# A change to a kernel

A Trainium2 kernel in Tile for eight cores. Each change is traced through the code before it is run; then its result is given, and at the end why.

## The inputs

From the reference program:

~~~python
kernel_name = 'mk_seq_postln_d1_jaxref_r4_f234b4'
~~~

The reference program's inputs, by name, type and shape, before any split over the cores:

~~~text
L0_attn_x: bfloat16 [16, 1024, 256]
L0_attn_W_in: bfloat16 [1024, 256]
L0_attn_b_in: bfloat16 [1024]
L0_attn_W_conv: bfloat16 [512, 1, 4]
L0_attn_b_conv: bfloat16 [512]
L0_attn_W_x: bfloat16 [544, 512]
L0_attn_b_x: bfloat16 [544]
L0_attn_W_out: bfloat16 [256, 512]
L0_attn_b_out: bfloat16 [256]
L0_attn_A_log: bfloat16 [512, 16]
L0_attn_D: bfloat16 [512]
L0_ffn_cn_w1: bfloat16 [256, 256]
L0_ffn_cn_b1: bfloat16 [256]
L0_ffn_cn_w2: bfloat16 [256, 128]
L0_ffn_cn_b2: bfloat16 [128]
L0_ffn_cn_w3: bfloat16 [128, 64]
L0_ffn_cn_b3: bfloat16 [64]
L0_ffn_cn_w4: bfloat16 [64, 1]
L0_ffn_cn_b4: bfloat16 [1]
L0_ffn_gc_w1: bfloat16 [256, 128]
L0_ffn_gc_b1: bfloat16 [128]
L0_ffn_gc_w2: bfloat16 [128, 64]
L0_ffn_gc_b2: bfloat16 [64]
L0_ffn_gc_w3: bfloat16 [64, 1]
L0_ffn_gc_b3: bfloat16 [1]
L0_ffn_adaptive_range: bfloat16 [1]
~~~

## The kernel

This version passes the check below. Parts that the changes do not touch are left out, as marked.

~~~python
from contextlib import contextmanager
import concourse.bass as bass
from concourse import mybir
from concourse.alu_op_type import AluOpType as ALU
from concourse.kernels.custom_comms.mesh import tile_mesh_allgather_device
from concourse.libnrt import PhysicalAddress, get_dma_mask_from_physical, logical_to_physical_core_id
from concourse.masks import make_identity
AF = mybir.ActivationFunctionType
F32, BF = mybir.dt.float32, mybir.dt.bfloat16
MANUAL = {mybir.EngineType.Activation, mybir.EngineType.PE, mybir.EngineType.DVE, mybir.EngineType.Pool}
GROUPS = [list(range(8))]
L, NH = 1024, 512
EPS = 1e-5
BASE = 0.1
LN_EXP = "natural_log_exp_and_others"
POOL_LAG = 3.9
PE_SPARE = 1.1
def input_shard_spec():
    return {"L0_attn_x": (("core_a", "core_b", "hbm"), None, None)}
def kernel(tc, ins, outs):
    nc = tc.nc
    with (
# ... lines 23 to 25 left out
        tc.tile_pool(name="dram", bufs=1, space=bass.MemoryType.DRAM) as dp,
# ... lines 27 to 33 left out
    def __init__(self, eng, dur, prio, after, fn, bank=False):
        self.eng, self.dur, self.prio, self.after, self.fn, self.bank = eng, dur, prio, after, fn, bank
        self.start = self.end = self.user = self.slot = None
class Plan:
    def __init__(self, banks):
        self.busy, self.held = {}, [[] for _ in range(banks)]
    def fit(self, eng, t, dur):
        for a, b in self.busy.get(eng, []):
            if t + dur <= a + 1e-9:
                break
            t = max(t, b)
        return t
# ... lines 46 to 77 left out
def in_order(ops, banks):
# ... lines 79 to 87 left out
    while queue:
# ... lines 89 to 96 left out
        if not queue[c]:
            del queue[c]
    return sorted(ops, key=lambda op: op.start)
class Kernel:
    def __init__(self, tc, ins, out, cp, sp, wp, dp, psB, psY, psM):
        self.tc, self.nc, self.ins, self.out = tc, tc.nc, ins, out
        self.cp, self.sp, self.wp, self.dp = cp, sp, wp, dp
        self.psB, self.psY, self.psM = psB, psY, psM
        self.wide = True
        self.flip = 0
    def bank(self):
        if self.wide:
            self.flip += 1
            if self.flip % 2:
                return self.psB.tile([128, L], F32, name="b", tag="b")[:, 0:NH]
        return self.psM.tile([128, NH], F32, name="m", tag="m")[:]
    def pm(self, p=128, w=NH):
        return self.bank()[:p, :w]
    def pt(self):
        if self.wide:
            self.flip += 1
            if self.flip % 2:
                return self.psB.tile([128, 2 * L], BF, name="bt", tag="b")[:, 0:L]
        return self.psM.tile([128, L], BF, name="mt", tag="m")[:]
    def ln_exp(self):
        self.nc.scalar.preload_act_table_set(LN_EXP)
    def I(self, k):
        return self.ins["L0_attn_" + k] if ("L0_attn_" + k) in self.ins else self.ins["L0_ffn_" + k]
    def load(self):
        nc, cp, sp, I = self.nc, self.cp, self.sp, self.I
        x, W = I("x"), I("W_in")
        self.xn = [[sp.tile([128, 4, 256], BF, name="xn", tag="yg", bufs=5) for _ in range(2)] for _ in range(2)]
        self.wnat = sp.tile([128, 8, 256], BF, name="wnat", tag="x1", bufs=1)
        ld = lambda q, o, i: q.dma_start(out=o, in_=i)
        blk = lambda a: a.rearrange("(b p) f -> p b f", p=128)
        S, A, G = nc.sync, nc.scalar, nc.gpsimd
        self.wconv = cp.tile([128, 4, 4], BF, name="wconv")
        self.browA = cp.tile([16, 128], BF, name="browA")
        self.browB = cp.tile([16, 128], BF, name="browB")
        self.wxn = sp.tile([128, 4, 512], BF, name="wxn", tag="st", bufs=1)
        self.wxn2 = self.wp.tile([32, 512], BF, name="wxn2", tag="u", bufs=2)
        self.alog = cp.tile([128, 4, 16], BF, name="alog")
        self.bB = cp.tile([1, 16], BF, name="bB")
        self.bC = cp.tile([16, 1], BF, name="bC")
# ... lines 141 to 153 left out
        self.bc_at = {"b_in": 0, "b_conv": 8, "b_x": 12}
        nc.vector.memset(self.browB[:], 0.0)
        r = 0
        for name, n in (("D", 4), ("b_out", 2), ("cn_b1", 2), ("cn_b2", 1), ("gc_b1", 1)):
# ... lines 158 to 167 left out
        self.won = sp.tile([128, 2, 512], BF, name="won", tag="yg", bufs=5)
        ld(S, self.won[:], blk(I("W_out")[:, :]))
        self.w1 = cp.tile([128, 2, 256], BF, name="w1")
        ld(S, self.w1[:], blk(I("cn_w1")[:, :]))
        self.b1r = cp.tile([128, 128], BF, name="b1r")
        G.memset(self.b1r[:], 0.0)
        ld(S, self.b1r[0:2, :], row(I("cn_b1")[:]))
        self.w2 = cp.tile([128, 2, 128], BF, name="w2")
        ld(S, self.w2[:], blk(I("cn_w2")[:, :]))
        self.w3 = cp.tile([128, 128], BF, name="w3")
        G.memset(self.w3[:, 64:128], 0.0)
        ld(S, self.w3[:, 0:64], I("cn_w3")[:, :])
        self.w4 = cp.tile([64, 2], BF, name="w4")
        ld(S, self.w4[:, 0:1], I("cn_w4")[:, :])
        ld(S, self.w4[:, 1:2], I("gc_w3")[:, :])
        self.g1 = cp.tile([128, 2, 128], BF, name="g1")
        ld(S, self.g1[:], blk(I("gc_w1")[:, :]))
        self.g2 = cp.tile([128, 64], BF, name="g2")
        ld(S, self.g2[:], I("gc_w2")[:, :])
        self.scal = cp.tile([128, 3], BF, name="scal")
        for i, k in enumerate(("cn_b4", "gc_b3", "adaptive_range")):
            ld(S, self.scal[:, i:i + 1], I(k)[None, :].to_broadcast([128, 1]))
    def setup_early(self):
        nc, cp = self.nc, self.cp
        self.ident = cp.tile([128, 128], BF, name="ident")
        make_identity(nc, self.ident[:])
        self.xT = []
        for s in range(2):
            self.xT.append(cp.tile([128, 2, L], BF, name=f"xT{s}"))
        self.wi = cp.tile([128, 2, 512], BF, name="wi")
        self.wr = cp.tile([128, 2, 512], BF, name="wr")
        self.wx = cp.tile([128, 4, 544], BF, name="wx")
        self.wo = cp.tile([128, 4, 256], BF, name="wo")
        self.bcol = cp.tile([128, 32], F32, name="bcol")
        self.one1 = cp.tile([1, 128], BF, name="one1")
        nc.vector.memset(self.one1[:], 1.0)
        self.eps = cp.tile([128, 1], F32, name="eps")
        nc.vector.memset(self.eps[:], EPS)
        self.carry = cp.tile([128, 64], F32, name="carry")
    def copy(self, eng, out, in_):
        if eng is self.nc.scalar:
            eng.activation(out, in_, AF.Copy)
        else:
            eng.tensor_copy(out, in_)
    def make_bcol(self, src, at):
        p = self.pt()
        self.nc.tensor.transpose(p[:, 0:16], src[:], self.ident[:16, :16])
        self.nc.vector.tensor_copy(self.bcol[:, at:at + 16], p[:, 0:16])
    def bc(self, name, i=0, p=128):
        c = self.bc_at[name] + i
        return self.bcol[:p, c:c + 1]
    def make_xT(self, s, h, eng):
        nc = self.nc
        def issue():
            p = self.pt()
            for k in range(2):
                for b in range(4):
                    c = k * NH + b * 128
                    nc.tensor.transpose(p[:, c:c + 128], self.xn[s][h][:, b, k * 128:(k + 1) * 128], self.ident[:])
            return p
        self.mm(issue, lambda p: self.copy(eng, self.xT[s][:, :, h * NH:(h + 1) * NH], p.rearrange("p (k t) -> p k t", k=2)), pe=0.53)
    def setup_w(self, dst, b0, eng):
        nc = self.nc
        p = self.pt()
        for k in range(2):
            for d in range(4):
                c = k * 512 + d * 128
                nc.tensor.transpose(p[:, c:c + 128], self.wnat[:, b0 + d, k * 128:(k + 1) * 128], self.ident[:])
        self.copy(eng, dst[:].rearrange("p a b -> p (a b)"), p)
    def setup_conv(self, d):
        nc = self.nc
        if d == 0:
            self.dgw = self.cp.tile([128, 4, 4, 128], BF, name="dgw")
        for tap in range(4):
            (nc.vector if d < 3 else nc.gpsimd).tensor_scalar(out=self.dgw[:, d, tap, :], in0=self.ident[:], scalar1=self.wconv[:, d, tap:tap + 1], scalar2=None, op0=ALU.mult)
    def setup_wx2(self, eng):
        nc = self.nc
        p = self.pt()
        for k in range(4):
            nc.tensor.transpose(p[:, k * 32:(k + 1) * 32], self.wxn2[:, k * 128:(k + 1) * 128], self.ident[:32, :32])
        self.copy(eng, self.wx[:, :, 512:544], p[:, 0:128].rearrange("p (a b) -> p a b", a=4))
    def setup_wx_first(self, eng):
        nc = self.nc
        p = self.pt()
        for k in range(4):
            nc.tensor.transpose(p[:, k * 128:(k + 1) * 128], self.wxn[:, 0, k * 128:(k + 1) * 128], self.ident[:])
        self.copy(eng, self.wx[:, :, 0:128], p[:, 0:512].rearrange("p (a b) -> p a b", a=4))
    def setup_wx_rest(self, eng):
        nc = self.nc
        for k2 in range(2):
            p = self.pt()
            for j in range(2):
                for o in range(1, 4):
                    c = j * 384 + (o - 1) * 128
                    nc.tensor.transpose(p[:, c:c + 128], self.wxn[:, o, (2 * k2 + j) * 128:(2 * k2 + j + 1) * 128], self.ident[:])
            self.copy(eng, self.wx[:, 2 * k2:2 * k2 + 2, 128:512], p[:, 0:768].rearrange("p (a b) -> p a b", a=2))
    def setup_A(self):
        nc, cp = self.nc, self.cp
        ea = cp.tile([128, 64], F32, name="ea")
        nc.scalar.activation(ea[:], self.alog[:].rearrange("p a b -> p (a b)"), AF.Exp)
        self.negA = cp.tile([128, 64], F32, name="negA")
        nc.gpsimd.tensor_scalar(out=self.negA[:], in0=ea[:], scalar1=-1.0, scalar2=None, op0=ALU.mult)
    def setup_D(self):
        nc = self.nc
        self.dD = self.cp.tile([128, 4, 128], BF, name="dD")
        for d in range(4):
            nc.vector.tensor_scalar(out=self.dD[:, d, :], in0=self.ident[:], scalar1=self.bc("D", d), scalar2=None, op0=ALU.mult)
    def setup_consts(self):
        nc, cp = self.nc, self.cp
        V = nc.gpsimd
        self.cm = cp.tile([128, 2, 256], BF, name="cm")
        V.memset(self.cm[:], -1.0 / 256)
        for k in range(2):
            V.tensor_scalar(out=self.cm[:, k, k * 128:(k + 1) * 128], in0=self.ident[:], scalar1=-1.0 / 256, scalar2=None, op0=ALU.add)
        self.ones = cp.tile([128, 128], BF, name="ones")
        V.memset(self.ones[:], 1.0 / 256)
        self.sg = cp.tile([128, 4], F32, name="sg")
        V.memset(self.sg[0:64, 0:1], 1.0)
        V.memset(self.sg[64:128, 0:1], -1.0)
    def setup_late(self):
        nc, cp = self.nc, self.cp
        V = nc.gpsimd
        self.t_pool += 1.6
        bo = cp.tile([128, 2], BF, name="bo")
        b0 = self.bc_at["b_out"]
        V.tensor_copy(bo[:], self.bcol[:, b0:b0 + 2])
        self.w4r = cp.tile([128, 128], BF, name="w4r")
        V.memset(self.w4r[:], 0.0)
        self.g3r = cp.tile([64, 128], BF, name="g3r")
        V.tensor_copy(self.w4r[0:64, :], self.w4[:, 0:1].to_broadcast([64, 128]))
        V.tensor_copy(self.g3r[:], self.w4[:, 1:2].to_broadcast([64, 128]))
        self.hb = cp.tile([128, 2], F32, name="hb")
        V.tensor_scalar(out=self.hb[:], in0=self.scal[:, 0:2], scalar1=0.5, scalar2=None, op0=ALU.mult)
        ar = cp.tile([128, 1], F32, name="ar")
        V.tensor_copy(ar[:], self.scal[:, 2:3])
        for i, c in ((1, 0.3), (2, 0.7)):
            V.tensor_scalar(out=self.sg[:, i:i + 1], in0=self.sg[:, 0:1], scalar1=ar[:], scalar2=c, op0=ALU.mult, op1=ALU.mult)
        V.tensor_scalar(out=self.sg[:, 3:4], in0=self.sg[:, 0:1], scalar1=BASE, scalar2=None, op0=ALU.mult)
        yield "next"
        yield "next"
        self.boc = cp.tile([128, 2], F32, name="boc")
        def wout(d2):
            p = self.pm()
            for j in range(2):
                d = 2 * d2 + j
                for k in range(2):
                    nc.tensor.matmul(p[:, j * 256:(j + 1) * 256], self.won[:, k, d * 128:(d + 1) * 128], self.cm[:, k, :], start=(k == 0), stop=(k == 1))
            return p
        def bout():
            p = self.pm(128, 2)
            for m in range(2):
                for k in range(2):
                    nc.tensor.matmul(p[:, m:m + 1], self.cm[:, k, m * 128:(m + 1) * 128], bo[:, k:k + 1], start=(k == 0), stop=(k == 1))
            return p
        for d2 in range(2):
            self.mm(lambda: wout(d2), lambda p, d2=d2: self.copy(nc.scalar, self.wo[:, 2 * d2:2 * d2 + 2, :].rearrange("p a b -> p (a b)"), p))
            yield 0.6
        self.mm(bout, lambda p: self.copy(nc.scalar, self.boc[:], p), pe=0.1)
        yield 0.2
    def start_seq(self, s):
# ... lines 328 to 332 left out
        for j in range(2):
            t = sp.tile([128, 2, L + 4], BF, name="xp", tag="o", bufs=2)
# ... lines 335 to 337 left out
        self.bt[s] = sp.tile([128, 8, 16], BF, name="bt", tag="bt", bufs=2)
        self.cd[s] = self.dp.tile([16, L], BF, name=f"cd{s}")
        self.dg[s] = [None] * 16
    def need(self, lst, d, tag, dt=BF):
        if lst[d] is None:
            lst[d] = self.sp.tile([128, L], dt, name=tag, tag=tag, bufs=5)
        return lst[d]
    def mm(self, issue, evac, pe=1.05):
        self.pe += pe
        if self.direct:
            evac(issue())
            return
        if len(self.pending) == 2:
            self.pending.pop(0)()
        p = issue()
        self.pending.append(lambda: evac(p))
    def drain(self):
        while self.pending:
            self.pending.pop(0)()
    def pro_xp(self, s, d, h, eng):
        nc, t = self.nc, h * NH
        def issue():
            p = self.pm()
            for k in range(2):
                nc.tensor.matmul(p, self.wi[:, k, d * 128:(d + 1) * 128], self.xT[s][:, k, t:t + NH], start=(k == 0), stop=(k == 1))
            return p
        def evac(p):
            o = self.xp[s][d][:, 3 + t:3 + t + NH]
            if eng is nc.scalar:
                eng.activation(o, p, AF.Identity, bias=self.bc("b_in", d))
            else:
                eng.tensor_scalar(out=o, in0=p, scalar1=self.bc("b_in", d), scalar2=None, op0=ALU.add)
        self.mm(issue, evac, pe=0.52)
    def pro_xi(self, s, d, h, fn):
        nc, t = self.nc, h * NH
        xi = self.need(self.xi[s], d, "xi")
        def issue():
            p = self.pm()
            for tap in range(4):
                nc.tensor.matmul(p, self.dgw[:, d, tap, :], self.xp[s][d][:, t + tap:t + tap + NH], start=(tap == 0), stop=(tap == 3))
            return p
        self.mm(issue, lambda p: nc.scalar.activation(xi[:, t:t + NH], p, fn, bias=self.bc("b_conv", d)))
    def pro_res(self, s, d, h, fn=AF.Identity):
        nc, t = self.nc, h * NH
        o = self.need(self.sres[s], d, "sres")
        def issue():
            p = self.pm()
            for k in range(2):
                nc.tensor.matmul(p, self.wr[:, k, d * 128:(d + 1) * 128], self.xT[s][:, k, t:t + NH], start=(k == 0), stop=(k == 1))
            return p
        self.mm(issue, lambda p: nc.scalar.activation(o[:, t:t + NH], p, fn, bias=self.bc("b_in", 4 + d)), pe=0.52)
    def pro_delta(self, s, d, h, fn=AF.Identity):
        nc, t = self.nc, h * NH
        o = self.need(self.dl[s], d, "dl", F32)
        def issue():
            p = self.pm()
            for k in range(4):
                nc.tensor.matmul(p, self.wx[:, k, d * 128:(d + 1) * 128], self.xi[s][k][:, t:t + NH], start=(k == 0), stop=(k == 3))
            return p
        self.mm(issue, lambda p: nc.scalar.activation(o[:, t:t + NH], p, fn, bias=self.bc("b_x", d)))
    def inplace(self, t, fn):
        self.nc.scalar.activation(t[:], t[:], fn)
    def pro_c(self, s, h, eng):
        nc, t = self.nc, h * NH
        def issue():
            p = self.pm(16)
            for k in range(4):
                nc.tensor.matmul(p, self.wx[:, k, 528:544], self.xi[s][k][:, t:t + NH], start=(k == 0), stop=(k == 3))
            return p
        def evac(p):
            c_sb = self.wp.tile([16, NH], BF, name="c_sb", tag="c_sb", bufs=1)
            if eng is nc.scalar:
                eng.activation(c_sb[:], p, AF.Identity, bias=self.bC[:])
            else:
                eng.tensor_scalar(out=c_sb[:], in0=p, scalar1=self.bC[:], scalar2=None, op0=ALU.add)
            nc.sync.dma_start(out=self.cd[s][:, t:t + NH], in_=c_sb[:])
        self.mm(issue, evac)
    def pro_b(self, s, h, eng):
        nc = self.nc
        def issue():
            p = self.pm(128, 64)
            for j in range(4):
                b, o = 4 * h + j, p[:, j * 16:(j + 1) * 16]
                for k in range(4):
                    nc.tensor.matmul(o, self.xi[s][k][:, b * 128:(b + 1) * 128], self.wx[:, k, 512:528], start=(k == 0), stop=False)
                nc.tensor.matmul(o, self.one1[:, 0:128], self.bB[:], start=False, stop=True)
            return p
        self.mm(issue, lambda p: self.copy(eng, self.bt[s][:, 4 * h:4 * h + 4, :].rearrange("p a b -> p (a b)"), p), pe=0.8)
    def pro_diag(self, s, n, h0=0, nh=2):
        nc = self.nc
        if self.dg[s][n] is None:
            self.dg[s][n] = self.sp.tile([128, 8, 128], BF, name="dg", tag="dg", bufs=18)
        t = self.dg[s][n]
        lo, k = 4 * h0, 4 * nh
        self.t_pool += 0.13 * k
        nc.gpsimd.affine_select(out=t[:, lo:lo + k, :], in_=self.bt[s][:, lo:lo + k, n:n + 1].to_broadcast([128, k, 128]), pattern=[[0, k], [-1, 128]],
                                compare_op=ALU.is_equal, fill=0.0, base=0, channel_multiplier=1)
    def pro_u(self, s, d, h0=0, nh=2, eng=None, evac=None, lag=0):
        nc = self.nc
        sl = slice(h0 * NH, (h0 + nh) * NH)
        if self.ut[s][d] is None:
            self.ut[s][d] = self.sp.tile([128, 8, 128], BF, name="ut", tag="ut", bufs=2)
        ut = self.ut[s][d]
        u = self.wp.tile([128, L], BF, name="u", tag="u", bufs=2)
        (eng or nc.gpsimd).tensor_tensor(out=u[:, sl], in0=self.dl[s][d][:, sl], in1=self.xi[s][d][:, sl], op=ALU.mult)
        if eng is None:
            self.t_pool += 1.04 * nh
        else:
            self.t_dve += 0.6 * nh
        for _ in range(lag):
            yield
        def issue():
            p = self.pt()
            for b in range(4 * h0, 4 * (h0 + nh)):
                nc.tensor.transpose(p[:, b * 128:(b + 1) * 128], u[:, b * 128:(b + 1) * 128], self.ident[:])
            return p
        self.mm(issue, lambda p: self.copy(evac or nc.scalar, ut[:, 4 * h0:4 * (h0 + nh), :].rearrange("p a b -> p (a b)"), p[:, sl]), pe=0.53)
    def side_u(self, *key):
        while key not in self.dl_ok:
            yield
        if key not in self.ut_ok:
            if key in ((0, 0, 1), (0, 1, 0)):
                yield from self.pro_u(*key, 1, eng=self.nc.vector, lag=1)
            else:
                yield from self.pro_u(*key[:2], *(key[2:] and (key[2], 1)), lag=5 if len(key) == 2 else 3)
            yield
        self.ut_ok.add(key)
    def now(self, gen):
        for _ in gen:
            pass
    def dl_ready(self, j):
        s, d, n, h = self.units[j]
        return (s, d, h or 0) in self.dl_ok or (s, d) in self.dl_ok
    def ut_key(self, j):
        s, d, n, h = self.units[j]
        return (s, d, h) if (s, d) in ((0, 0), (0, 1)) else (s, d)
    def u_exp(self, j):
        nc = self.nc
        s, d, n, h = self.units[j]
        a = self.wp.tile([128, L], F32, name="a", tag="a", bufs=6)
        q = d * 16 + n
        if h is None:
            nc.scalar.activation(a[:], self.dl[s][d][:], AF.Exp, scale=self.negA[:, q:q + 1])
        else:
            for k in range(2):
                nc.scalar.activation(a[:, k * NH:(k + 1) * NH], self.dl[s][d][:, h * NH:(h + 1) * NH], AF.Exp, scale=self.negA[:, q + k:q + k + 1])
        self.ua[j] = a
    def u_c(self, j):
        nc = self.nc
        s, d, n, h = self.units[j]
        c = self.wp.tile([128, L], BF, name="c", tag="c", bufs=4)
        if h is None:
            nc.sync.dma_start(out=c[:], in_=self.cd[s][n:n + 1, :].to_broadcast([128, L]))
        else:
            t = h * NH
            nc.sync.dma_start(out=c[:].rearrange("p (j t) -> p j t", j=2), in_=self.cd[s][n:n + 2, t:t + NH][None, :, :].to_broadcast([128, 2, NH]))
        self.uc[j] = c
    def u_b(self, j):
        nc = self.nc
        s, d, n, h = self.units[j]
        b = self.psB.tile([128, L], F32, name="b", tag="b")
        for i in range(8):
            t, m = (i, n) if h is None else (4 * h + i % 4, n + i // 4)
            nc.tensor.matmul(b[:, i * 128:(i + 1) * 128], self.ut[s][d][:, t, :], self.dg[s][m][:, t, :], start=True, stop=True)
        self.ub[j] = b
    def hc_engine(self, lag):
        self.t_dve += 2.22
        t = max(self.t_pool, self.t_dve) + 2.07
        if t - self.t_dve > lag:
            self.t_dve += 0.75
            return self.nc.vector
        self.t_pool = t
        return self.nc.gpsimd
    def u_scan(self, j, hc_eng):
# ... lines 512 to 514 left out
        hh = self.wp.tile([128, L], BF, name="h", tag="h", bufs=4)
        hc = self.wp.tile([128, L], BF, name="hc", tag="hc", bufs=4)
        q = d * 16 + n
        if h is None:
            nc.vector.tensor_tensor_scan(out=hh[:], data0=a[:], data1=b[:], initial=0.0, op0=ALU.mult, op1=ALU.add)
        else:
            for k in range(2):
                sl = slice(k * NH, (k + 1) * NH)
                nc.vector.tensor_tensor_scan(out=hh[:, sl], data0=a[:, sl], data1=b[:, sl], initial=self.carry[:, q + k:q + k + 1] if h else 0.0, op0=ALU.mult, op1=ALU.add)
            if h == 0:
                nc.gpsimd.tensor_copy(self.carry[:, q:q + 2], hh[:].rearrange("p (j t) -> p j t", j=2)[:, :, NH - 1])
        hc_eng.tensor_tensor(out=hc[:], in0=hh[:], in1=c[:], op=ALU.mult)
        self.uhc[j] = hc
    def u_y(self, j):
# ... lines 529 to 532 left out
        if n == 0:
            self.y = self.psY.tile([128, L], F32, name="y", tag="y")
# ... lines 535 to 538 left out
        for k in range(2):
            o = self.y[:, 0:NH] if pair else self.y[:, k * NH:(k + 1) * NH]
            if k == 0 and self.pe < 0.3 and j < len(self.units) - 4:
                nc.tensor.matmul(o, self.warm[:, 0:128], self.warm[:], start=False, stop=False)
            nc.tensor.matmul(o, self.ident[:], hc[:, k * NH:(k + 1) * NH], start=False, stop=last and (k == 1 or not pair))
        if last:
            self.t_dve += 0.6 if pair else 1.15
            if self.yg[s][d] is None:
                self.yg[s][d] = self.sp.tile([128, L], BF, name="yg", tag="yg", bufs=5)
            sl = slice(h * NH, (h + 1) * NH) if pair else slice(0, L)
            nc.vector.tensor_tensor(out=self.yg[s][d][:, sl], in0=self.y[:, 0:NH] if pair else self.y[:], in1=self.sres[s][d][:, sl], op=ALU.mult)
            self.yg_ok = j
    def start_epi(self, s):
        self.x1[s] = self.sp.tile([128, 2, L], BF, name="x1", tag="x1", bufs=1)
        self.msum = self.wp.tile([128, 4], F32, name="msum", tag="msum", bufs=1)
    def ln1(self, s, h):
        nc, wp = self.nc, self.wp
        sl = slice(h * NH, (h + 1) * NH)
        if self.wide:
            sq = wp.tile([128, 2, NH], BF, name="sq", tag="h", bufs=4)
            cen = wp.tile([128, 2, NH], F32, name="cen", tag="a", bufs=6)
            rs = wp.tile([128, L], F32, name="rs", tag="a", bufs=6)[:, :NH]
        else:
            sq = wp.tile([128, 2, NH], BF, name="sq", tag="h2", bufs=1)
            cen = wp.tile([128, 2, NH], F32, name="cen", tag="h1", bufs=1)
            rs = wp.tile([128, NH], F32, name="rs", tag="h3", bufs=1)[:]
        def lin(m):
            p = self.pm()
            for k in range(2):
                nc.tensor.matmul(p, self.cm[:, k, m * 128:(m + 1) * 128], self.xT[s][:, k, sl], start=(k == 0), stop=False)
            for d in range(4):
                nc.tensor.matmul(p, self.wo[:, d, m * 128:(m + 1) * 128], self.yg[s][d][:, sl], start=False, stop=(d == 3))
            return p
        def evac(m, p):
            if self.wide:
                nc.vector.tensor_scalar(out=cen[:, m, :], in0=p, scalar1=self.boc[:, m:m + 1], scalar2=None, op0=ALU.add)
            else:
                nc.scalar.activation(cen[:, m, :], p, AF.Identity, bias=self.boc[:, m:m + 1])
            nc.scalar.activation(sq[:, m, :], p, AF.Square, bias=self.boc[:, m:m + 1])
        def var():
            p = self.pm()
            for m in range(2):
                nc.tensor.matmul(p, self.ones[:], sq[:, m, :], start=(m == 0), stop=(m == 1))
            return p
        def root(p):
            nc.scalar.activation(rs, p, AF.Ln, bias=self.eps[:])
            nc.scalar.activation(rs, rs, AF.Exp, scale=-0.5)
# ... lines 586 to 588 left out
        yield "next"
        self.drain()
        yield "next"
        self.mm(var, root, pe=0.52)
        yield 1.1
        yield "next"
        self.drain()
        yield "next"
        for m in range(2):
            nc.vector.scalar_tensor_tensor(out=self.x1[s][:, m, sl], in0=cen[:, m, :], scalar=1.0, in1=rs, op0=ALU.mult, op1=ALU.mult,
                                           accum_out=self.msum[:, 2 * m + h:2 * m + h + 1])
    def gmean(self, s):
        nc, wp = self.nc, self.wp
        self.mean = wp.tile([128, 2], BF, name="mean", tag="mean", bufs=1)
        mf = wp.tile([128, 2], F32, name="mf", tag="mf", bufs=1)
        nc.vector.tensor_tensor(out=mf[:], in0=self.msum[:, 0:4:2], in1=self.msum[:, 1:4:2], op=ALU.add)
        nc.vector.tensor_scalar(out=self.mean[:], in0=mf[:], scalar1=1.0 / L, scalar2=None, op0=ALU.mult)
    def gnet(self, s):
        nc, wp = self.nc, self.wp
# ... lines 608 to 611 left out
        a1 = wp.tile([128, 1], BF, name="ga1", tag="ga1", bufs=1)
# ... lines 613 to 616 left out
        a2 = wp.tile([64, 1], BF, name="ga2", tag="ga2", bufs=1)
# ... lines 618 to 621 left out
        tg = wp.tile([128, 1], F32, name="tg", tag="tg", bufs=1)
        nc.scalar.activation(tg[:], p, AF.Tanh, scale=0.5, bias=self.hb[:, 1:2])
        self.c0 = wp.tile([128, 1], F32, name="c0", tag="c0", bufs=1)
        self.tg = tg
        yield
    def gset(self):
        self.nc.vector.tensor_scalar(out=self.c0[:], in0=self.tg[:], scalar1=self.sg[:, 2:3], scalar2=self.sg[:, 3:4], op0=ALU.mult, op1=ALU.add)
    def rsqrt(self, v):
        nc, wp = self.nc, self.wp
        I32 = mybir.dt.int32
        y = wp.tile([128, 4], F32, name="rsy", tag="rsy", bufs=1)
        t = wp.tile([128, 4], F32, name="rst", tag="rst", bufs=1)
        nc.vector.tensor_scalar(out=t[:].bitcast(I32), in0=v.bitcast(I32), scalar1=1, scalar2=None, op0=ALU.logical_shift_right)
        nc.vector.tensor_scalar(out=y[:].bitcast(I32), in0=t[:].bitcast(I32), scalar1=-1.0, scalar2=float(0x5F3759DF), op0=ALU.mult, op1=ALU.add)
        for _ in range(2):
            nc.vector.scalar_tensor_tensor(out=t[:], in0=y[:], scalar=-0.5, in1=y[:], op0=ALU.mult, op1=ALU.mult)
            nc.vector.tensor_tensor(out=t[:], in0=t[:], in1=v, op=ALU.mult)
            nc.vector.scalar_tensor_tensor(out=y[:], in0=t[:], scalar=1.5, in1=y[:], op0=ALU.add, op1=ALU.mult)
        return y
    def keep_warm(self, n=1, w=NH):
        for _ in range(n):
            self.nc.tensor.matmul(self.cold[:, 0:w], self.warm[:, 0:128], self.warm[:, 0:w], start=True, stop=True)
    def net_tiles(self):
        self.h1 = self.wp.tile([128, 2, L], BF, name="h1", tag="h1", bufs=1)
        self.h2 = self.wp.tile([128, L], BF, name="h2", tag="h2", bufs=1)
        self.h3 = self.wp.tile([128, L], BF, name="h3", tag="h3", bufs=1)
    def o_tile(self):
        return self.sp.tile([128, 2, L + 4], BF, name="o", tag="o", bufs=2)
    def stage1(self, sl, o):
        nc = self.nc
        for m in range(2):
            p = self.pm()[:, :sl.stop - sl.start]
            for k in range(2):
                nc.tensor.matmul(p, self.w1[:, k, m * 128:(m + 1) * 128], o[:, k, sl], start=(k == 0), stop=(k == 1))
            nc.scalar.activation(self.h1[:, m, sl], p, AF.Gelu, bias=self.bc("cn_b1", m))
    def stage2(self, sl):
        nc = self.nc
        p = self.pm()[:, :sl.stop - sl.start]
        for k in range(2):
            nc.tensor.matmul(p, self.w2[:, k, :], self.h1[:, k, sl], start=(k == 0), stop=(k == 1))
        nc.scalar.activation(self.h2[:, sl], p, AF.Gelu, bias=self.bc("cn_b2"))
    def stage3(self, sl):
        nc = self.nc
        p = self.pm()[:, :sl.stop - sl.start]
        nc.tensor.matmul(p, self.w3[:], self.h2[:, sl], start=True, stop=True)
        nc.scalar.activation(self.h3[:, sl], p, AF.Gelu, bias=self.bc("cn_b3"))
    def stage4(self, sl):
        nc, wp = self.nc, self.wp
        p = self.pm()[:, :sl.stop - sl.start]
        nc.tensor.matmul(p, self.w4r[:], self.h3[:, sl], start=True, stop=True)
        th = wp.tile([128, NH], BF, name="th", tag="th", bufs=2)[:, :sl.stop - sl.start]
        nc.scalar.activation(th, p, AF.Tanh, scale=0.5, bias=self.hb[:, 0:1])
        return th
    def update(self, sl, th, o, no):
        for _ in self.update_parts(sl, th, o, no):
            pass
    def update_parts(self, sl, th, o, no):
        nc, wp = self.nc, self.wp
        w = sl.stop - sl.start
        self.t_dve += 1.9
        cps = wp.tile([128, NH], BF, name="cps", tag="cps", bufs=2)[:, :w]
        nc.vector.tensor_scalar(out=cps, in0=th, scalar1=self.sg[:, 1:2], scalar2=self.c0[:], op0=ALU.mult, op1=ALU.add)
        mm = wp.tile([128, 2, NH], BF, name="mm", tag="mm", bufs=2)[:, :, :w]
        nc.vector.tensor_tensor(out=mm, in0=cps[:, None, :].to_broadcast([128, 2, w]), in1=o[:, :, sl], op=ALU.mult)
        yield
        nc.vector.tensor_tensor(out=no[:, 0, sl], in0=o[:, 0, sl], in1=mm[:, 1, :], op=ALU.add)
        nc.vector.tensor_tensor(out=no[:, 1, sl], in0=o[:, 1, sl], in1=mm[:, 0, :], op=ALU.subtract)
    def ln2_mm(self, b2, src, p, first):
        for j in range(2):
            for k in range(2):
                t = src[:, k, b2 * 256:(b2 + 1) * 256].rearrange("p (c j) -> p j c", j=2)[:, j, :]
                self.nc.tensor.matmul(p[:, j * 256:(j + 1) * 256], t, self.cm[:, k, :], start=first and j + k == 0, stop=not first and j + k == 2)
        return p
    def ln2_sq(self, p, ss):
        junk = self.wp.tile([128, 256], BF, name="junk", tag="junk", bufs=1)
        for j in range(2):
            self.nc.scalar.activation(junk[:], p[:, j * 256:(j + 1) * 256], AF.Square, accum_out=ss[:, j:j + 1])
    def ln2(self, s, b2, o):
        nc, wp = self.nc, self.wp
        def evac(p):
            ss = wp.tile([128, 2], F32, name="ss", tag="ss", bufs=2)
            self.ln2_sq(p, ss)
            rs = wp.tile([128, 2], F32, name="rs2", tag="rs2", bufs=2)
            nc.scalar.activation(rs[:], ss[:], AF.Ln, scale=1.0 / 256, bias=self.eps[:])
            nc.scalar.activation(rs[:], rs[:], AF.Exp, scale=-0.5)
            for j in range(2):
                nc.scalar.activation(self.st[:, 2 * b2 + j, :], p[:, j * 256:(j + 1) * 256], AF.Copy, scale=rs[:, j:j + 1])
        def issue():
            p = self.ln2_mm(b2, self.x1[s], self.pm(), True)
            return self.ln2_mm(b2, o, p, False)
        self.mm(issue, evac)
    def ln2_pair_end(self, c0, ps, ss, by_act):
        nc, wp = self.nc, self.wp
        if by_act:
            rs = wp.tile([128, 4], F32, name="rs4", tag="rs4", bufs=1)
            nc.scalar.activation(rs[:], ss[:], AF.Ln, scale=1.0 / 256, bias=self.eps[:])
            nc.scalar.activation(rs[:], rs[:], AF.Exp, scale=-0.5)
        else:
            v = wp.tile([128, 4], F32, name="rsv", tag="rsv", bufs=1)
            nc.vector.tensor_scalar(out=v[:], in0=ss[:], scalar1=1.0 / 256, scalar2=EPS, op0=ALU.mult, op1=ALU.add)
            rs = self.rsqrt(v[:])
        for c, p in enumerate(ps):
            for j in range(2):
                q = self.st[:, 2 * (c0 + c) + j, :]
                r = rs[:, 2 * c + j:2 * c + j + 1]
                if by_act and j:
                    nc.scalar.activation(q, p[:, j * 256:(j + 1) * 256], AF.Copy, scale=r)
                else:
                    nc.vector.tensor_scalar(out=q, in0=p[:, j * 256:(j + 1) * 256], scalar1=r, scalar2=None, op0=ALU.mult)
    def gather(self, s, b, every):
        nc = self.nc
        tile_mesh_allgather_device(self.tc, every[:], self.st[:, b, :], "R p f -> S p R f", replica_groups=GROUPS)
        yield "next"
        yield "next"
        o = self.out[:, :, :].rearrange("(r s) (b p j) f -> s b j p r f", s=2, p=128, j=2)[s]
        nc.sync.dma_start(out=o[b // 2, b % 2], in_=every[:])
    @contextmanager
    def first_core(self, s):
        nc, tc = self.nc, self.tc
        ET = mybir.EngineType
        recv = []
        for b2 in range(4):
            recv.append([self.sp.tile([128, 4, 512], BF, name="rv", tag="dl", bufs=5) if b2 < 2 else self.wp.tile([128, 4, 512], BF, name="rv", tag="a", bufs=6) for _ in range(2)])
# ... lines 745 to 763 left out
    def gate(self, u):
        while self.ui < u:
            yield None
    def rest0(self):
        nc = self.nc
        self.make_xT(0, 1, nc.scalar)
        yield "next"
        self.drain()
        self.setup_wx_rest(nc.scalar)
        self.pro_xp(0, 0, 1, nc.scalar)
        yield "next"
        half = lambda t, h: t[:, h * NH:(h + 1) * NH]
        spl = lambda d, h: nc.scalar.activation(half(self.dl[0][d], h), half(self.dl[0][d], h), AF.Softplus)
        self.drain()
        self.pro_xp(0, 1, 1, nc.scalar)
        self.pro_xp(0, 2, 1, nc.scalar)
        yield "next"
        self.drain()
        self.pro_delta(0, 1, 0)
        self.pro_xp(0, 3, 1, nc.scalar)
        yield "next"
        self.drain()
        spl(1, 0)
        self.ln_exp()
        self.dl_ok.add((0, 1, 0))
        self.side.append(self.side_u(0, 1, 0))
        self.setup_w(self.wr, 4, nc.scalar)
        yield "next"
        for d in range(4):
            self.pro_xi(0, d, 1, AF.Identity)
            yield "next"
        self.drain()
        self.hold = self.direct = True
        for d in range(2):
# ... lines 798 to 808 left out
        self.pro_b(0, 1, nc.scalar)
        self.drain()
        spl(0, 1)
        self.dl_ok.add((0, 0, 1))
        self.side.append(self.side_u(0, 0, 1))
        self.ln_exp()
        for n in range(4):
# ... lines 816 to 819 left out
        yield "next"
        self.drain()
        self.c_ok.add((0, 1))
        yield "next"
# ... lines 824 to 830 left out
        yield "next"
        self.drain()
        spl(1, 1)
        self.dl_ok.add((0, 1, 1))
        self.side.append(self.side_u(0, 1, 1))
        for d in range(2, 4):
            self.inplace(self.dl[0][d], AF.Softplus)
# ... lines 838 to 847 left out
    def res_burst(self, s, ds):
        self.drain()
        self.hold = self.direct = True
        for k, d in enumerate(ds):
            for h in range(2):
                self.pro_res(s, d, h, AF.Silu)
            if k < len(ds) - 1:
                yield "next"
        self.ln_exp()
        self.hold = self.direct = False
        yield 4.0
    def pro1(self):
        nc, s = self.nc, 1
        yield from self.gate(18)
        self.start_seq(1)
        for d in range(5):
# ... lines 864 to 866 left out
                    yield 0.57
            if d == 4:
                yield from self.gate(35)
            if d:
                for h in range(2):
                    self.pro_xi(s, d - 1, h, AF.Identity)
                    yield 0.57
        yield "next"
        self.drain()
        for t in self.xi[s] + self.sres[0][2:]:
            self.inplace(t, AF.Silu)
        self.ln_exp()
        yield 8.3
        for h in range(2):
            self.pro_b(s, h, nc.scalar)
            yield 0.6
            self.pro_c(s, h, nc.scalar)
            yield 0.9
        yield "next"
        self.drain()
        self.b_done = True
        self.c_ok.add((1, 0))
        self.c_ok.add((1, 1))
        yield from self.gate(36)
        for d in range(4):
            if d == 3:
                yield from self.gate(47)
            for h in range(2):
                self.pro_delta(s, d, h)
                yield 0.57
        yield "next"
        self.drain()
        for d in range(4):
            self.inplace(self.dl[s][d], AF.Softplus)
            self.dl_ok.add((s, d))
        self.ln_exp()
        yield 6.4
        self.side.append(self.side_u(s, 0))
        yield from self.res_burst(s, (0, 1, 2, 3))
        yield from self.setup_late()
    def epi0(self):
        s = 0
        yield from self.gate(67)
        self.start_epi(s)
        for h in range(2):
            yield from self.ln1(s, h)
        self.gmean(s)
        H = [slice(0, NH), slice(NH, L)]
        o = self.x1[s]
        for i in range(3):
            yield 2.0
            self.drain()
            self.hold = True
            self.net_tiles()
            for h in H:
                self.stage1(h, o)
                yield "next"
            g = self.gnet(s) if i == 0 else iter(())
            for st in (self.stage2, self.stage3):
                next(g, None)
                for h in H:
                    st(h)
                yield "next"
            next(g, None)
            th = [self.stage4(h) for h in H]
            self.ln_exp()
            self.hold = False
            yield "next"
            no = self.o_tile()
            if i == 0:
                self.gset()
            for h, t in zip(H, th):
                self.update(h, t, o, no)
                yield "next"
            o = no
        self.st = self.sp.tile([128, 8, 256], BF, name="st", tag="st", bufs=1)
        for b2 in range(4):
            self.ln2(s, b2, o)
            yield 1.9
        yield "next"
        self.drain()
        yield from self.gate(97)
        every = [self.sp.tile([128, 8, 256], BF, name="every", tag="dl", bufs=5) for _ in range(2)]
        self.side.append(self.gathers(s, every))
    def gathers(self, s, every):
        for b in range(8):
            yield from self.gather(s, b, every[b % 2])
    def epi1a(self):
        s = 1
        yield from self.gate(115)
        self.start_epi(s)
        yield from self.ln1(s, 0)
        yield 3.0
        yield "next"
        self.drain()
        self.hold = True
        self.net_tiles()
# ... lines 964 to 971 left out
    def tail_lin(self, m):
        nc, s, sl = self.nc, 1, slice(NH, L)
        p = self.pm()
        for k in range(2):
            nc.tensor.matmul(p, self.cm[:, k, m * 128:(m + 1) * 128], self.xT[s][:, k, sl], start=(k == 0), stop=False)
        for d in range(3):
            nc.tensor.matmul(p, self.wo[:, d, m * 128:(m + 1) * 128], self.yg[s][d][:, sl], start=False, stop=False)
        self.ps.append(p)
    def tail(self):
        nc, wp, s, ps = self.nc, self.wp, 1, self.ps
        A, P, V = nc.scalar, nc.tensor, nc.vector
        self.direct = True
        N = len(self.units)
# ... lines 985 to 987 left out
        self.cold = self.psY.tile([128, L], F32, name="cold", tag="y")
        sq = wp.tile([128, 2, NH], BF, name="sq", tag="h", bufs=4)
        rs = wp.tile([128, L], F32, name="rs", tag="a", bufs=6)[:, :NH]
        bank = [self.psB.tile([128, L], F32, name="b", tag="b")[:, 0:NH] for _ in range(2)] + ps
# ... lines 992 to 998 left out
        th = wp.tile([128, L], BF, name="tht", tag="hc", bufs=4)
# ... lines 1000 to 1009 left out
        W = 256
        C = [slice(c * W, (c + 1) * W) for c in range(L // W)]
        ot = [self.o_tile(), self.o_tile()]
        self.st = self.sp.tile([128, 8, 256], BF, name="st", tag="st", bufs=1)
        src = [x1, ot[0], ot[1], ot[0]]
        ss = wp.tile([128, L], F32, name="sst", tag="a", bufs=6)
        which = wp.tile([128, L], BF, name="which", tag="c", bufs=4)
# ... lines 1017 to 1023 left out
        def add(eng, dur, prio, after, fn, bank=False, of=None):
            op = Op(eng, dur, prio, [a for a in after if a], fn, bank)
            if of:
                of.user = op
            ops.append(op)
            return op
        mh = wp.tile([128, 4], BF, name="mh", tag="mh", bufs=1)
        mean = add("V", 0.1, -1, [], lambda op: V.tensor_scalar(out=mh[:], in0=self.msum[:], scalar1=1.0 / L, scalar2=None, op0=ALU.mult))
        a1 = wp.tile([128, 1], BF, name="ga1", tag="ga1", bufs=1)
        a2 = wp.tile([64, 1], BF, name="ga2", tag="ga2", bufs=1)
        tg = wp.tile([128, 1], F32, name="tg", tag="tg", bufs=1)
        self.c0 = wp.tile([128, 1], F32, name="c0", tag="c0", bufs=1)
        self.tg = tg
        def g1(op):
            for k in range(4):
                P.matmul(bank[op.slot][:, 0:1], self.g1[:, k // 2, :], mh[:, k:k + 1], start=(k == 0), stop=(k == 3))
# ... lines 1040 to 1047 left out
        def chunk(c):
            sl, last, last0 = C[c], None, None
            for i in range(3):
                if i or c > 1:
                    pb = add("P", 0.26, c, [last0 or q1], lambda op: P.matmul(bank[op.slot], self.b1r[:], which[:, :NH], start=True, stop=False), True)
                    def s1(op, i=i, pb=pb):
                        p = bank[pb.slot]
                        for k in range(2):
                            for m in range(2):
                                P.matmul(p[:, m * W:(m + 1) * W], self.w1[:, k, m * 128:(m + 1) * 128], src[i][:, k, sl], start=False, stop=(k == 1 and m == 1))
                    last = add("P", 0.52, c, [last, pb], s1)
                    last = add("A", 0.48, c, [last], lambda op, pb=pb: A.activation(self.h1[:, :, sl], bank[pb.slot].rearrange("p (m t) -> p m t", m=2), AF.Gelu), of=pb)
                    def s2(op):
                        for k in range(2):
                            P.matmul(bank[op.slot][:, 0:W], self.w2[:, k, :], self.h1[:, k, sl], start=(k == 0), stop=(k == 1))
# ... lines 1063 to 1072 left out
                last = add("V", 0.4, c, [last], lambda op, up=up: next(up, None))
            ends.append(last0)
            pl = add("P", 0.55, c, [last0], lambda op: self.ln2_mm(c, x1, bank[op.slot], True), True)
            last = add("P", 0.55, c, [last, pl], lambda op: self.ln2_mm(c, src[3], bank[pl.slot], False))
            def square(op, j):
                q = bank[pl.slot][:, j * 256:(j + 1) * 256]
                junk = wp.tile([128, 256], BF, name="junk", tag="junk", bufs=1)
                A.activation(junk[:], q, AF.Square, accum_out=ss[c][:, j:j + 1])
            s0 = add("A", 0.36, c, [last], lambda op: square(op, 0))
            s1 = add("A", 0.36, c, [last], lambda op: square(op, 1))
            def root(op):
                if op.eng == "A":
                    A.activation(ss[c], ss[c], AF.Ln, scale=1.0 / 256, bias=self.eps[:])
                    A.activation(ss[c], ss[c], AF.Exp, scale=-0.5)
                else:
                    nc.gpsimd.tensor_scalar(out=ss[c], in0=ss[c], scalar1=1.0 / 256, scalar2=EPS, op0=ALU.mult, op1=ALU.add)
                    nc.gpsimd.tensor_tensor(out=ss[c], in0=ss[c], in1=half, op=ALU.pow)
# ... lines 1090 to 1094 left out
            def row(op, j):
                q = bank[pl.slot][:, j * 256:(j + 1) * 256]
                if op.eng == "A":
                    A.activation(self.st[:, 2 * c + j, :], q, AF.Copy, scale=ss[c][:, j:j + 1])
                else:
                    V.tensor_scalar(out=self.st[:, 2 * c + j, :], in0=q, scalar1=ss[c][:, j:j + 1], scalar2=None, op0=ALU.mult)
# ... lines 1101 to 1112 left out
    def diags(self, n):
        while self.b_done and self.dn <= min(n, 15):
            self.pro_diag(1, self.dn)
            self.dn += 1
    def step(self):
        c = next(self.bg[0], False)
        if c is False:
            self.bg.pop(0)
            return True
        if c is None or c == "next":
            return False
        self.credit -= c
        return True
    def pump(self, budget):
        self.pe = 0.0 if self.hold else max(self.pe - PE_SPARE, 0.0)
        if not self.hold:
            self.drain()
        for g in list(self.side):
            if next(g, False) is False:
                self.side.remove(g)
        self.credit = min(self.credit + budget, 2.0)
        while self.bg and (self.hold or (self.credit > 0 and self.pe < PE_SPARE)) and self.step():
            pass
    def flush(self, done):
        k = 0
        while not done():
            self.step()
            k += 1
            assert k < 500, "gated"
    def exps(self, i):
        k = 1 if i < 40 and self.ne > i + 2 and i % 2 == 0 else 2
        while k and self.ne < len(self.units) and self.ne <= i + 5 and not self.hold and self.dl_ready(self.ne):
            self.u_exp(self.ne)
            self.ne += 1
            k -= 1
    def run(self):
# ... lines 1149 to 1154 left out
        self.pe = 0.0
        self.pending, self.side = [], []
        self.ut_ok = {(0, 0, 0)}
        self.t_dve = self.t_pool = 0.0
# ... lines 1159 to 1162 left out
        V, A = nc.vector, nc.scalar
# ... lines 1164 to 1166 left out
        warm = self.warm = self.cp.tile([128, NH], BF, name="warm")
# ... lines 1168 to 1202 left out
        self.direct = True
        self.now(self.pro_u(0, 0, 0, 1, eng=V, evac=V))
        c[0]()
        self.wide = self.direct = False
# ... lines 1207 to 1211 left out
        N = len(units)
# ... lines 1213 to 1217 left out
        for i, (s, d, n, h) in enumerate(units):
# ... lines 1219 to 1222 left out
            if not self.hold:
                self.drain()
            if self.half1 and self.dh < 16:
                for _ in range(2):
                    self.pro_diag(0, self.dh, 1, 1)
                    self.dh += 1
            self.exps(i)
            if self.ne <= i:
                self.flush(lambda: not self.hold and self.dl_ready(i))
                self.exps(i)
            while self.ncl < N and self.ncl <= i + 3:
                s1, _, _, h1 = units[self.ncl]
                if not ((s1, h1 or 0) in self.c_ok and (s1, 1 if h1 is None else h1) in self.c_ok):
                    break
                self.u_c(self.ncl)
                self.ncl += 1
            if i + 1 < N:
                s1, d1, n1, h1 = units[i + 1]
                if s1 == 1 and d1 == 0:
                    self.flush(lambda: self.b_done)
                    self.diags(n1)
                if i + 1 == 16:
                    self.flush(lambda: self.half1 and (0, 1) in self.c_ok)
                key = self.ut_key(i + 1)
                if key not in self.ut_ok:
                    self.flush(lambda: key in self.dl_ok)
                    while self.side:
                        self.now(self.side.pop(0))
                    if key not in self.ut_ok:
                        self.now(self.pro_u(*key[:2], *(key[2:] and (key[2], 1))))
                    self.drain()
                    self.ut_ok.add(key)
                self.u_b(i + 1)
            if i == N - 1:
                self.flush(lambda: not self.bg)
                self.drain()
                self.ps = []
                for m in range(2):
                    self.u_y(N - 4 + m)
                    self.tail_lin(m)
            self.u_scan(i, nc.vector if i == N - 1 else self.hc_engine(9.0 if i < 2 else POOL_LAG if i < N - 6 else 2.4))
            if 3 <= i < N - 1:
                self.u_y(i - 3)
# ... lines 1266 to 1279 left out
~~~

## The check

Each version is built for the chip and then run in the instruction-level simulator with its race detector on. The run must end, and the outputs must be finite and agree with the reference within bounds. A version can fail by a data race, a semaphore race, a deadlock, NaN or inf, wrong values, a read of memory that it has not written, or a refusal by the build. The simulator fills memory that was never written with NaN and refuses most reads of bytes that still belong to an earlier tile. Tile gives a tile its slot at its first write; tiles of one tag take their slots in the order in which the code first writes them, while other ready work may be reordered; a deadlock over slots is found when the kernel is built. The race detector takes semaphore waits and drains, with what follows from them, as order. Queue order serves between TensorE's matmuls and transposes, except in the row-tile case below; on another engine it does not order a compute instruction's write after an earlier compute instruction's read, whatever the distance. It also counts as data races, when nothing orders them, two engines on one PSUM bank and 32-partition quadrant, reads included; two matmuls from different row tiles of one tiling mode into one bank and quadrant; and two Pool instructions in which different Q7 cores both read or both write the same 16 partitions, the cores being counted from each operand's start partition. A wait on an engine's compute instruction covers its earlier compute instructions. Most reads of SBUF or PSUM bytes last written under another tensor's name are refused, padding included.

## Change 1, to the kernel above

~~~diff
--- before.py
+++ after.py
@@ -456,8 +456,8 @@
         while key not in self.dl_ok:
             yield
         if key not in self.ut_ok:
-            if key in ((0, 0, 1), (0, 1, 0)):
-                yield from self.pro_u(*key, 1, eng=self.nc.vector, lag=1)
+            if key[0] == 0 and key[1] < 2:
+                yield from self.pro_u(*key, 1, eng=self.nc.vector, lag=1 - key[2])
             else:
                 yield from self.pro_u(*key[:2], *(key[2:] and (key[2], 1)), lag=5 if len(key) == 2 else 3)
             yield
@@ -900,8 +900,9 @@
             self.inplace(self.dl[s][d], AF.Softplus)
             self.dl_ok.add((s, d))
         self.ln_exp()
+        yield "next"
+        self.side.append(self.side_u(s, 0))
         yield 6.4
-        self.side.append(self.side_u(s, 0))
         yield from self.res_burst(s, (0, 1, 2, 3))
         yield from self.setup_late()
     def epi0(self):
~~~

### Trace

1. Hunks in order.
   - Hunk 1, `side_u`: the test becomes `key[0] == 0 and key[1] < 2`, and the lag becomes `1 - key[2]`. It touches tag "u" (2 slots), tag "ut" (2 slots), a psM bank through `pt`, and the `t_dve`/`t_pool` estimates.
   - Hunk 2, `pro1`: a `yield "next"` is added, and `side.append(self.side_u(s, 0))` moves before `yield 6.4`. It touches u, ut(1,0) and a psM bank, and delays `res_burst` (tag "sres").

2. Which keys take the new branch? The printed appends with s=0 and d<2 are (0,1,0), (0,0,1) and (0,1,1). (0,0,0) is in `ut_ok` from the start.
   - (0,1,0): DVE, lag 1, as before.
   - (0,0,1): DVE, lag 0 instead of 1.
   - (0,1,1): DVE, lag 0, instead of Pool with lag 3.
   
   `key[2]` exists, since `ut_key` gives three-part keys for (0,0) and (0,1). The call `pro_u(0, 1, 1, 1, ...)` has h0=1 and nh=1, the same slice 512..1023 as the old call. Keys (0,2), (0,3) and (1,d) still go to `else`.

3. Is the moved multiply legal on DVE? `u[:, sl]` is BF in SBUF, `dl` is F32 and `xi` is BF, all [128, 512] from partition 0. The two SBUF inputs start in the same quadrant, so the hang rule on the Trainium skill's VectorE page is not met. DVE and Pool may contend for the shared port, which costs time only.

4. Are the multiply's bytes written by then? The tensor_tensor is emitted before any lag, at the same first `next` as before. For (0,1,1), `spl(1, 1)` precedes `dl_ok.add((0, 1, 1))` and the append. `xi` half 1 is written by `pro_xi(0, d, 1, AF.Identity)`; its later activation lies in omitted lines, and the multiply's place relative to them is unchanged. The ACT-to-DVE dependency is Tile's to wait on.

5. Does lag 0 break the u slots? The transposes now follow the multiply in the same call. Before, an open u tile stayed for three pumps for (0,1,1) and for one for (0,0,1). At each new allocation of "u" the earlier readers have therefore been emitted no later than before, and two slots are under less pressure.

6. Does lag 0 overfill PSUM? `mm` either evacuates at once under `direct`, or pops the oldest when `len(self.pending) == 2` before `issue()`. At most two pending results exist. The places in `rest0` and `res_burst` that set `direct` drain first, so no third bank is held. Lines 798–808, 816–819 and 824–830 are left out; the closing argument rests on `mm` itself.

7. Side effect of the counters: `t_dve += 0.6` replaces `t_pool += 1.04` for (0,1,1). `hc_engine` may choose differently for some units. Both choices run a BF SBUF product into "hc" with 4 slots, and its consumers stay the same, so Tile orders either one.

8. Hunk 2, inputs of `side_u(1, 0)`. `self.inplace(self.dl[s][d], AF.Softplus)` and `dl_ok.add((s, d))` for all four d come before the append. xi of sequence 1 got its Silu earlier in `pro1`. The first `next` passes the gate; Pool multiplies; five yields follow, then transposes and a Copy on ACT. The Trainium skill's ScalarE page says copy is in every set, so `ln_exp` needs no change.

9. Can the earlier evacuation of ut(1,0) deadlock on its slot? With two "ut" slots, the order is (0,0), (0,1), (0,2), (0,3), (1,0), so (1,0) needs (0,2) free. Pair units fill 0..31, d=2 fills 32..47, d=3 fills 48..63. `gate(47)` stands before the last delta; `u_b(47)`, the last reader of ut(0,2), is emitted at i=46. The append comes pumps later, and the copy five more pumps on. ut(0,3) is forced into `ut_ok` by i=47 at latest, before `u_b(48)`. Both orderings hold: no later instruction is needed to free the slot.

10. Does the mm of (1,0) meet `res_burst`? If it falls before, `res_burst` starts with `self.drain()`. If it falls inside, `direct` evacuates immediately.

11. Is the later `res_burst` harmful? The extra "next" shifts it by about one pump. `sres` slots of sequence 0 are then freed no later relative to it. Its readers, from `u_y(79)` on, stand far behind. `epi0` follows `pro1` in sequence. If side work is unfinished at i=63, the loop runs `self.now(self.side.pop(0))`, and that generator ends because its key is already in `dl_ok`.

12. Weighing: no fault was found. The riskiest new access is the earlier first write of ut(1,0), closed by `yield from self.gate(47)` together with `self.u_b(i + 1)`. Next is the DVE multiply for (0,1,1), closed by the `spl(1, 1)` before its append. The forecast is that the version passes.

Verdict before the run: it passes the check (chance of passing: 90 in 100).

### Result

The version read memory that it had not written, or went out of bounds.

~~~text
concourse.bass_interp.WorkerFailure: Worker process crashed during simulation: 1 (exit code 1), 2 (exit code 1), 3 (exit code 1), 4 (exit code 1), 5 (exit code 1), 6 (exit code 1), 7 (exit code 1), 8 (exit code 1)
Worker 1 raised RuntimeError: Attempt to read data for sbuf tensor ut_3228 (id: 562) accessed memory that's potentially conflicting with
- ut_2480 (line 439, id: 419)
(The other workers' errors are in this exception's `raised`, and on stderr.)
~~~

## Trying a fix

Worker 1 read ut_3228 (id 562) where the bytes still belonged to ut_2480 (line 439, id 419), an earlier tile of the two-slot tag "ut". So `u_b` was emitted before the copy into the newer tile. In `side_u`, `pro_u` ends in `mm`, which only appends that copy to `pending`; after one `yield`, `side_u` adds the key to `ut_ok`. `pump` and the top of the loop drain only when `hold` is false. `epi0` sets `hold` without `direct` over several "next" yields, so the key can be accepted while its copy waits. Likely the added `yield "next"` in `pro1` shifted `epi0` so that a sequence 1 transpose falls there; the appends of the later keys are left out. The copy must precede the mark. A drain in `side_u` covers every key and keeps both hunks; the loop's fallback and the printed `c_ok` and `b_done` marks already drain.

~~~diff
--- before.py
+++ after.py
@@ -462,4 +462,5 @@
                 yield from self.pro_u(*key[:2], *(key[2:] and (key[2], 1)), lag=5 if len(key) == 2 else 3)
             yield
+            self.drain()
         self.ut_ok.add(key)
     def now(self, gen):
~~~

Every key that `side_u` puts into `ut_ok` now has its copy emitted first, so `u_b` reads written bytes even under `hold`. Outside `hold` the pump has usually emptied `pending` already. Inside it the drain frees a PSUM bank sooner, and the copy needs no other activation table. No tile is added. The remaining risk is that the shifted order hides another fault, or that the unprinted appends play a different part than supposed. Chance of passing: 82 in 100.

The patched version passed the check.

The pass bears out that a copy was issued after its read, since the patch only drains before the mark; a chip did not run it. Both hunks stay. What is given up is little: under `hold` the copy enters ScalarE's order before later stage work. The run does not show which hunk or key was at fault; the "likely" shift of `epi0` and the appends is a guess at left-out lines. No other printed mark needs mending.

## Why change 1 failed

The rule, from the code: `ut_ok` licenses `u_b` to read `self.ut[s][d]`, so the copy must be issued before `self.ut_ok.add(key)`. Before the change nothing in `side_u` enforced that; only the timing of pumps against the held stretches did. The key is likely (1, 3), read first at unit 104. By the code a chip would be harmed: these matmuls would take the earlier tile's data (not run).

The trace in hindsight. Step 6 left the first gap: its bank count holds, but it settled `pending` by that count and by the drains before `direct`. It never asked when a pending copy is issued if `hold` is set without `direct`. Step 10 tested the queued copy only against `res_burst`, where `direct` evacuates at once. Step 11 saw the pump shift but stopped at "`epi0` follows `pro1` in sequence", without carrying the shift to the boundary at unit 104, which may fall inside a held stretch. Step 12's "no fault was found" fell with them.

Laying `self.ut_ok.add(key)` beside `if not self.hold: self.drain()` would have shown that the flag can precede the write. The exact unit depends partly on lines left out, but the unguarded flag is printed, and the patched version passed with that flag guarded and both hunks kept. The slot order in step 9 concerns a different danger.

To carry over. When a change moves work by pumps in a generator schedule with deferred evacuations, check that each ready flag is set only after the deferred write is issued, also while a hold suspends the drains.
